# A change to a kernel

A Trainium2 kernel in raw Bass. Each change is traced through the code before it is run; then its result is given, and at the end why.

## The inputs

The reference program's inputs, by name, type and shape:

~~~text
x: float32 [32, 128, 128]
ctx_1024: float32 [32, 128, 128]
L0_xattn_Wq: float32 [128, 128]
L0_xattn_bq: float32 [128]
L0_xattn_Wk: float32 [128, 128]
L0_xattn_bk: float32 [128]
L0_xattn_Wv: float32 [128, 128]
L0_xattn_bv: float32 [128]
L0_xattn_Wo: float32 [128, 128]
L0_xattn_bo: float32 [128]
L0_ffn_conf_w: float32 [8, 128]
L0_ffn_conf_b: float32 [8]
L0_ffn_gate_w: float32 [8, 512, 128]
L0_ffn_up_w: float32 [8, 512, 128]
L0_ffn_down_w: float32 [8, 128, 512]
L0_ffn_wealth: float32 [8]
~~~

## The kernel

This version passes the check below. Parts that the changes do not touch are left out, as marked.

~~~python
import math
from contextlib import ExitStack
import concourse.bass as bass
from concourse import mybir
ALU = mybir.AluOpType
ACT = mybir.ActivationFunctionType
AX_X = mybir.AxisListType.X
F32 = mybir.dt.float32
F16 = mybir.dt.float16
BF16 = mybir.dt.bfloat16
U32 = mybir.dt.uint32
I32 = mybir.dt.int32
P = 128
WSCALE = 64.0
# ... lines 15 to 17 left out
def attention_moe_kernel(nc, x_tok, ctx_t, qk_pack, vo_pack, w_pack, out_tok):
    L, NB, D = x_tok.shape
    E, _, I3 = w_pack.shape
    I = I3 // 3
    H, HD = 16, D // 16
    UB = 4
    UNITS = NB // UB
# ... lines 25 to 27 left out
    RG = 4
# ... lines 29 to 49 left out
    with ExitStack() as ctx:
        def sb(name, shape, dt=F32):
            return ctx.enter_context(nc.sbuf_tensor(name, shape, dt))
        def sem(name):
            return ctx.enter_context(nc.semaphore(name))
# ... lines 55 to 72 left out
        bq_one, bk_one = sb("bq_one", [P, 1]), sb("bk_one", [P, 1])
# ... lines 74 to 110 left out
        chosen = sb("chosen", [P, UB, E], BF16)
        chosen_sum = sb("chosen_sum", [P, E])
# ... lines 113 to 118 stand in the diff
        rows_to = [sb(f"rows_to{i}", [P, TOP, UB], U32) for i in range(2)]
        pair_id = sb("pair_id", [P, UB, TOP], U32)
# ... lines 121 to 154 left out
        w_raw = [sb(f"w_raw{i}", [P, 3, I]) for i in range(2)]
        W = 3 * IC * P
        w_hi = sb("w_hi", [P, E * W], F16)
        w_lo = sb("w_lo", [P, E * W], F16)
        METAS = 8
# ... lines 160 to 163 left out
        silu_warm = sb("silu_warm", [P, 1])
# ... lines 165 to 185 left out
        low_banks = [ctx.enter_context(nc.psum_tensor(f"bank{i}", [P, 512], F32)) for i in range(2)]
        scores4 = ctx.enter_context(nc.psum_tensor("scores4", [P, RG, 512], F32))
        high_banks = [ctx.enter_context(nc.psum_tensor(f"bank{i}", [P, 512], F32)) for i in range(6, 8)]
        bank = [b[:] for b in low_banks] + [scores4[:, r, :] for r in range(RG)] + [b[:] for b in high_banks]
# ... lines 190 to 196 left out
        w_loaded = [sem(f"w_loaded{i}") for i in range(2)]
# ... lines 198 to 214 left out
        scores_ps = sem("scores_ps")
        diag_done = sem("diag_done")
        off_done = sem("off_done")
# ... lines 218 to 254 left out
        pad_at_done = sem("pad_at_done")
        full_ps = sem("full_ps")
# ... lines 257 to 263 stand in the diff
        gate_ps = sem("gate_ps")
        up_ps = sem("up_ps")
# ... lines 266 to 272 left out
        y_loaded = [sem(f"y_loaded{i}") for i in range(UNITS)]
        sum_done = sem("sum_done")
# ... lines 275 to 288 stand in the diff
                step(i, i % 4)
        def size(i):
            return 1 if isinstance(i, int) and i >= PAIRS else TB
# ... lines 292 to 309 left out
        def first(u):
            return isinstance(u, int) and u == 0
        def last(u):
            return isinstance(u, int) and u == UNITS - 1
        @block.sync
        def _(sp):
            def load_unit(u, par):
                if not (isinstance(u, int) and u < 2):
                    sp.wait_ge(x_loaded[par], 16 * ((u - par) // 2) if isinstance(u, int) else 16 * (u // 2))
                sp.dma_start(x_all[:, bass.ds(u * UB, UB), :], x_tok[:, bass.ds(u * UB, UB), :]).then_inc(x_loaded[par], 16)
                if not (isinstance(u, int) and u < 2):
                    sp.wait_ge(v_ps, 2 * (u - 1))
# ... lines 322 to 329 stand in the diff
            sp.dma_start(vo_s[:], vo_pack).then_inc(const_loaded, 16)
            load_w(0, 0)
# ... lines 332 to 336 left out
            sp.wait_ge(const_made, N_MADE)
            pad_rows = pad_row[:].unsqueeze(1).to_broadcast([P, TB, ROW])
            sp.dma_start(by_expert[E * REGION:E * REGION + TT, :].rearrange("(s p) r -> p s r", s=TB), pad_rows).then_inc(padded, 16)
            def pad():
                sp.wait_ge(pad_at_done, 1)
                for e in range(E):
                    at = sp.value_load(pad_at[0:1, e:e + 1], min_val=e * REGION, max_val=e * REGION + NT)
                    sp.dma_start(by_expert[bass.ds(at, TT), :].rearrange("(s p) r -> p s r", s=TB), pad_rows).then_inc(padded, 16)
            def load_tile(i, k):
                if i == 0:
                    sp.wait_ge(full_table, FULL_TABLE)
                    for rows in dispatched:
                        sp.wait_ge(rows, 16 * UB * TOP * FULL_UNITS // 2)
                if i == FULL - 3:
                    pad()
                if i == FULL:
                    sp.wait_ge(padded, 16 * (E + 1))
                    sp.wait_ge(table, ROWS_AT)
                    for rows in dispatched:
                        sp.wait_ge(rows, 16 * NB * TOP // 2)
                at = sp.value_load(row_at[0:1, bass.ds(i, 1)], min_val=0, max_val=E * REGION)
                if at_least(i, 4):
                    sp.wait_ge(up_ps, blocks(i - 3))
                if at_least(i, METAS):
                    sp.wait_ge(y_stored[k], meta_free(i))
                sp.dma_start_transpose(xgT[:, k, :, 0:size(i) * P], by_expert_halves[bass.ds(at, size(i) * P), 0:2 * D]).then_inc(xgT_loaded[k], 16)
                sp.dma_start(row_meta[:, i % METAS, 0:size(i)], by_expert[bass.ds(at, size(i) * P), D:D + 2].rearrange("(s p) r -> p s r", s=size(i))).then_inc(meta_loaded[i % METAS], 16)
            SINGLE_AT = FULL + 1
            def load_single(j):
                if j == 0:
                    sp.wait_ge(table, TABLE)
                    sp.wait_ge(av_done, UB * UNITS)
                col = sp.value_load(cols_at[0:1, 1 + PAIRS + j:2 + PAIRS + j], min_val=0, max_val=(E - 1) * 3 * I)
                held = single_w[j]
                sp.dma_start(held[:, 0:W1], w_hi[:, bass.ds(col, W1)]).then_inc(single_loaded[j], 16)
# ... lines 372 to 383 left out
            for u in range(UNITS):
                sp.wait_ge(out_done, u + 1)
                sp.dma_start(out_tok[:, bass.ds(u * UB, UB), :], x_all[:, bass.ds(u * UB, UB), :]).then_inc(stored, 16)
            sp.wait_ge(stored, 16 * UNITS)
        @block.gpsimd
        def _(pool):
            n_made = [0]
            def made(ins):
                ins.then_inc(const_made, 1)
                n_made[0] += 1
                pool.wait_ge(const_made, n_made[0])
            def rstd(mv_done, mv, ve, nm, ve_done, rs, rs_done, shift, shift_done, u):
                pool.wait_ge(mv_done, UB * (u + 1))
                pool.tensor_tensor(nm[:], zero[:], mv[:, :, 0], ALU.subtract).then_inc(ve_done, 1)
# ... lines 398 to 401 left out
                pool.tensor_tensor(shift[:], nm[:], rs[:], ALU.mult).then_inc(shift_done, 1)
            def front(u):
                if u == 1:
                    pool.wait_ge(xhat_done, UB)
                rstd(mv1_done, mv1, ve1, nm1, ve1_done, rstd1, rstd1_done, shift1, shift1_done, u)
            def tail(u):
                rstd(mv2_done, mv2, ve2, nm2, ve2_done, rstd2, rstd2_done, shift2, shift2_done, u)
            def tail_rows(u, par):
                pool.wait_ge(row_hi_done, u + 1)
                for s in range(TOP):
                    pool.tensor_tensor(row_halves[par][:, :, s, D:2 * D], x2hat[par][:], row_halves[par][:, :, s, 0:D], ALU.subtract).then_inc(row_lo_done, 1)
                if not first(u):
                    pool.wait_ge(id_next, u)
                pool.tensor_tensor(row_ids[par][:, :, :, D + 1], pair_id[:], unit_start[:], ALU.add).then_inc(row_id_done, 1)
            def dispatch(u, batches):
                if 0 in batches:
                    rows_ready(u)
                for b in batches:
                    for s in range(TOP):
                        scatter(u, b, s)
# ... lines 422 to 424 left out
            def rows_ready(u):
                pool.wait_ge(row_lo_done, TOP * (u + 1))
                pool.wait_ge(weights_done, TOP * (u + 1))
# ... lines 428 to 443 stand in the diff
                    scatter(u - 2, 0, 1)
                    pool.wait_ge(x2T_copied, u)
# ... lines 446 to 451 left out
                    scatter(u - 2, 2, 1)
                    pool.wait_ge(off_done, UB * u + 4)
# ... lines 454 to 461 stand in the diff
            made(pool.memset(eps[:], EPS))
            made(pool.memset(seed_bias[:], SEED_BIAS))
            made(pool.memset(half_one[:], 0.5))
            made(pool.memset(half_scale[:], 0.5 / WSCALE))
            made(pool.memset(zero[:], 0.0))
            made(pool.memset(causal[:], 1.0))
            for half in range(2):
                rows = slice(half * CH, half * CH + CH)
                made(pool.affine_select(causal[rows, :], causal[rows, :], [[1, CH]], ALU.is_ge, 0.0, base=0, channel_multiplier=-1))
            ones_h = ones[:, 0:H].rearrange("p (r j) -> p r j", r=RG)
            made(pool.affine_select(headsel[:], ones_h, [[-4 * HD, RG], [-HD, 4]], ALU.is_ge, 0.0, base=0, channel_multiplier=1))
            made(pool.affine_select(headsel[:], headsel[:], [[4 * HD, RG], [HD, 4]], ALU.is_ge, 0.0, base=HD - 1, channel_multiplier=-1))
# ... lines 474 to 479 stand in the diff
            made(pool.iota(full_no[:], [[TB, FULL]], base=0, channel_multiplier=0, allow_small_or_imprecise_dtypes=True))
            made(pool.memset(taken_to[:], 0.0))
            made(pool.iota(block_at[:, 0:LATER_PAIRS], [[TB, LATER_PAIRS]], base=0, channel_multiplier=0, allow_small_or_imprecise_dtypes=True))
# ... lines 483 to 488 left out
            made(pool.memset(before[:], 0.0))
            made(pool.memset(unit_ids[:], TOP * UT))
            made(pool.memset(unit_start[:], 0))
# ... lines 492 to 508 stand in the diff
                    dispatch(UNITS - 1, [i - 5])
# ... lines 510 to 518 stand in the diff
                                   ACT.Identity, bias=shift[:, b:b + 1], scale=rs[:, b:b + 1]).then_inc(done, 1)
            def front_norm(u):
                act.wait_ge(shift1_done, u + 1)
                if not first(u):
                    act.wait_ge(xT_ps, u)
                norm(xhat, u, rstd1, shift1, xhat_done)
            def tail_norm(u, par):
                act.wait_ge(shift2_done, u + 1)
                if u >= 2:
                    act.wait_ge(row_lo_done, TOP * (u - 1))
                norm(x2hat[par], u, rstd2, shift2, x2hat_done)
            def front_copy_x(u):
                act.wait_ge(xT_ps, u + 1)
                act.activation(xT[:], bank[0][:], ACT.Copy).then_inc(xT_copied, 1)
            def front_neg(u, m):
                ps, ready, bneg = ((bank[1], k_ps, bk_neg), (bank[0], q_ps, bq_neg))[m]
                act.wait_ge(ready, u + 1)
                act.activation(expn[:, m, :], ps[:], ACT.Relu, bias=bneg[:], scale=-1.0).then_inc(neg_done, 1)
            def front_exp(u, m):
                act.wait_ge(neg_done, 2 * u + m + 1)
                act.activation(expn[:, m, :], expn[:, m, :], ACT.Exp, scale=-1.0).then_inc(exp_done, 1)
            def front_keys(u, par, js):
                act.wait_ge(qk_done, 2 * u + 1)
                if not (isinstance(u, int) and u < 2):
                    act.wait_ge(scores_ps, UB * (u - 1))
                for j in js:
                    act.activation(Kexp[par][:, :, j, :], kT[:].rearrange("p (c s) -> p c s", s=CH), ACT.Copy,
                                   scale=headmask[:, j:j + 1]).then_inc(kexp_done, 1)
            def z_seed(u):
                act.wait_ge(z_done, UB * (u + 1))
                if first(u):
                    act.wait_ge(const_made, N_EARLY)
                else:
                    act.wait_ge(rz_done, u)
                act.activation(zinv[:], Z[:].bitcast(I32), ACT.Exp, bias=seed_bias[:], scale=SEED_SCALE).then_inc(zseed_done, 1)
            def z_series(u):
                act.wait_ge(zerr_done, u + 1)
                act.activation(zser[:], Z[:], ACT.Square, bias=1.0).then_inc(zsq_done, 1)
                act.wait_ge(zsq_done, u + 1)
                act.activation(zser[:], zser[:], ACT.Square, bias=half_one[:]).then_inc(zser_done, 1)
            def off_scores(u, b):
                act.wait_ge(scores_ps, UB * u + b + 1)
                if b >= 2 or not first(u):
                    act.wait_ge(av_done, UB * u + b - 1)
                act.activation(Pm[:, b % 2, :, CH:L].rearrange("p (r j) t -> p r j t", r=RG),
                               score_groups[:, :, :, CH:L], ACT.Copy).then_inc(off_done, 1)
            def tail_x2(u, par):
                act.wait_ge(x2T_ps, u + 1)
                act.activation(x2T[:], tail_bank(u), ACT.Copy).then_inc(x2T_copied, 1)
            def tail_rows(u, par):
                act.wait_ge(x2hat_done, UB * (u + 1))
                if u >= 2:
                    act.wait_ge(dispatched[par], 16 * UB * TOP * (u // 2))
                act.activation(row_halves[par][:, :, :, 0:D], x2hat[par][:].unsqueeze(2).to_broadcast([P, UB, TOP, D]), ACT.Copy).then_inc(row_hi_done, 1)
            def tail_tanh1(u):
                act.wait_ge(lg_ps, u + 1)
                act.activation(conf_t[:], tail_bank(u)[:, 0:UB * E].rearrange("p (b e) -> p b e", b=UB), ACT.Tanh, scale=0.5).then_inc(lg_tanh, 1)
            def tail_tanh2(u):
                act.wait_ge(vdiff_done, u + 1)
                if not first(u):
                    act.wait_ge(weights_done, TOP * u)
                act.activation(vtanh[:], vdiff[:], ACT.Tanh, scale=0.5).then_inc(vtanh_done, 1)
            def tail_weights(u, par):
                act.wait_ge(vtanh_done, u + 1)
                for s, sign in enumerate((-1.0, 1.0)):
                    act.activation(token_rows[par][:, :, s, D], vtanh[:], ACT.Identity, bias=half_scale[:],
# ... lines 585 to 623 stand in the diff
            act.wait_ge(const_dve, 5)
            front_neg(0, 0)
            front_copy_x(0)
            front_exp(0, 0)
# ... lines 628 to 634 stand in the diff
                if at_least(i, 4):
                    act.wait_ge(y_stored[kk], stored_before(i))
                for s in range(size(i)):
                    act.activation(y_sb[:, kk, s, :], bank[6 + kk % 2][:, s * P:(s + 1) * P], ACT.Copy,
                                   scale=row_meta[:, i % METAS, s, 0:1]).then_inc(y_done, 1)
            def silu_of(i, q):
# ... lines 641 to 645 left out
                act.activation(silu[:, slot, :], bank[slot], ACT.Silu, scale=1.0 / WSCALE).then_inc(silu_done, 1)
            def high(i, k, q):
# ... lines 648 to 651 left out
                act.activation(hid_hi[:, k % 2, slot, :], hid[:, slot, :], ACT.Copy).then_inc(hi_done, 1)
            def tile_step(i, k):
# ... lines 654 to 666 left out
                if i == 2:
                    tail_x2(UNITS - 1, (UNITS - 1) % 2)
                if i == 3:
                    tail_rows(UNITS - 1, (UNITS - 1) % 2)
# ... lines 671 to 677 stand in the diff
            def stats(u, st, st_done):
                for b in range(UB):
                    dve.bn_stats(st[:, b, :], x_all[:, bass.ds(u * UB + b, 1), :].rearrange("p o d -> p (o d)")).then_inc(st_done, 1)
# ... lines 681 to 693 left out
            def tail_stats(u):
                dve.wait_ge(x1_done, u + 1)
                carry(2)
                stats(u, stats2, stats2_done)
            def tail_aggregate(u):
                dve.wait_ge(stats2_done, UB * (u + 1))
                carry(3)
                aggregate(mv2, stats2, mv2_done)
            def elu_k(u, par):
                dve.wait_ge(exp_done, 2 * u + 1)
                dve.scalar_tensor_tensor(kT[:], bank[1][:], bk_one[:], expn[:, 0, :], ALU.add, ALU.max).then_inc(qk_done, 1)
            def elu_q(u, par):
                dve.wait_ge(exp_done, 2 * u + 2)
                dve.scalar_tensor_tensor(qT[par][:], bank[0][:], bq_one[:], expn[:, 1, :], ALU.add, ALU.max).then_inc(qk_done, 1)
            def front_v(u, par):
# ... lines 709 to 717 left out
            def front_z(u, par):
                if not first(u):
                    dve.wait_ge(o_done, u)
                for b in range(UB):
                    cols = slice(b * L, (b + 1) * L)
                    dve.tensor_tensor_scan(Z[:, cols], ones[:], qT[par][:, cols], 0.0, ALU.mult, ALU.subtract).then_inc(z_done, 1)
            def front_zerr(u):
                dve.wait_ge(zseed_done, u + 1)
                dve.tensor_tensor(Z[:], Z[:], zinv[:], ALU.mult).then_inc(zerr_done, 1)
            def front_rz(u):
                dve.wait_ge(zerr_done, u + 1)
                dve.scalar_tensor_tensor(zinv[:], Z[:], 2.0, zinv[:], ALU.add, ALU.mult).then_inc(zlin_done, 1)
                dve.wait_ge(zlin_done, u + 1)
# ... lines 731 to 737 stand in the diff
                    dve.tensor_tensor(Pm[:, b % 2, :, at:at + CH].rearrange("p (r j) t -> p r j t", r=RG),
                                      score_groups[:, :, :, at:at + CH],
                                      causal[:].unsqueeze(1).unsqueeze(1).to_broadcast([P, RG, 2, CH]), ALU.mult).then_inc(diag_done, 1)
            def tail_o(u, par):
                dve.wait_ge(av_done, UB * (u + 1))
                dve.wait_ge(rz_done, u + 1)
                dve.tensor_tensor(oT[:], bank[6][:], Z[:], ALU.mult).then_inc(o_done, 1)
            def tail_x1(u):
                dve.wait_ge(ao_ps, u + 1)
                xu = x_all[:, bass.ds(u * UB, UB), :]
                dve.tensor_tensor(xu, tail_bank(u).rearrange("p (b d) -> p b d", b=UB), xu, ALU.add).then_inc(x1_done, 1)
            def tail_bids(u):
# ... lines 750 to 752 left out
                dve.scalar_tensor_tensor(bids[:], conf_t[:], 1.0, wealth_half[:].unsqueeze(1).to_broadcast([P, UB, E]),
                                         ALU.add, ALU.mult).then_inc(router, 1)
# ... lines 755 to 759 left out
                dve.tensor_tensor(vdiff[:], top[:, :, 1], top[:, :, 0], ALU.subtract).then_inc(vdiff_done, 1)
            def tail_choose(u):
# ... lines 762 to 773 left out
            def tail_place(u):
# ... lines 775 to 779 left out
                dve.tensor_tensor(place[:], hot[:], rank[:].unsqueeze(1).to_broadcast([P, TOP, UB, E]), ALU.mult).then_inc(placing, 1)
                dve.tensor_tensor(before[:], before[:], chosen_sum[:], ALU.add).then_inc(before_done, 1)
                dve.wait_ge(placing, 3 * u + 3)
                if u >= 2:
# ... lines 784 to 793 stand in the diff
                n_full[0] += 1
                dve.wait_ge(full_table, n_full[0])
            row_bits = P.bit_length() - 1
            def full_segments():
                dve.wait_ge(full_ps, 1)
                full_entry(dve.tensor_copy(full_u[:], bank[0][0:1, 0:E]))
                full_entry(dve.tensor_scalar(full_u[:], full_u[:], row_bits + 1, 1, ALU.logical_shift_right, ALU.logical_shift_left))
                full_entry(dve.tensor_copy(full[:], full_u[:]))
                full_entry(dve.tensor_tensor_scan(full_to[:], ones[0:1, 0:E], full[:], 0.0, ALU.mult, ALU.add))
                full_entry(dve.tensor_scalar(full_step[:], full[:], float(-P), float(REGION), ALU.mult, ALU.add))
            def full_tiles():
# ... lines 805 to 843 left out
            def table_columns():
# ... lines 845 to 848 left out
                entry(dve.tensor_scalar(cols_at[:, 1 + FULL:1 + TILES], tile_col[:], float((E - 1) * 3 * I), None, ALU.min))
                assert n_table[0] == TABLE, n_table[0]
# ... lines 851 to 882 stand in the diff
                    tail_choose(u - 1)
                mask_scores(u, 3)
# ... lines 885 to 890 stand in the diff
                    dve.tensor_scalar(Kexp[0][:, :, j, :], kT[:].rearrange("p (c s) -> p c s", s=CH), headmask[:, j:j + 1], None,
                                      ALU.mult).then_inc(kexp_done, 1)
# ... lines 893 to 896 left out
            for b_c, b_n, b_1 in ((bk_c, bk_neg, bk_one), (bq_c, bq_neg, bq_one)):
                dve.tensor_scalar(b_n[:], b_c, -1.0, None, ALU.mult).then_inc(const_dve, 1)
# ... lines 899 to 908 left out
            elu_q(0, 0)
            dve.wait_ge(const_loaded, 16)
# ... lines 911 to 918 stand in the diff
                dve.wait_ge(up_ps, step + 1)
                if at_least(i, 1):
                    dve.wait_ge(lo_done, step - 1)
                dve.scalar_tensor_tensor(hid[:, slot, :], bank[2 + slot], 1.0 / WSCALE, silu[:, slot, :],
                                         ALU.mult, ALU.mult).then_inc(hid_done, 1)
            def low(i, k, q):
                slot = half_slot(i, q)
# ... lines 926 to 936 stand in the diff
                        tail_bids(UNITS - 1)
                if i == 0:
                    tail_stats(UNITS - 1)
# ... lines 940 to 962 left out
        def _(pe):
            def front_transpose_x(u):
                pe.wait_ge(xhat_done, UB * (u + 1))
                if not first(u):
                    pe.wait_ge(vexp_done, 4 * u + 4)
                for b in range(UB):
                    ins = pe.transpose(bank[0][:, b * L:(b + 1) * L], xhat[:, b, :], ident[:])
                ins.then_inc(xT_ps, 1)
            def front_project_k(u, par):
                if u < 2:
                    pe.wait_ge(ctx_loaded[par], 16)
                else:
                    pe.wait_ge(vexp_done, 4 * u + 2)
                pe.matmul(bank[1], Wk_s, cT[par][:], start=True, stop=True).then_inc(k_ps, 1)
            def front_project_q(u):
                pe.wait_ge(xT_copied, u + 1)
                pe.matmul(bank[0], Wq_s, xT[:], start=True, stop=True).then_inc(q_ps, 1)
# ... lines 980 to 990 left out
            def scores(u, par, b):
                if b == 0:
                    pe.wait_ge(kexp_done, 4 * (u + 1))
# ... lines 994 to 999 stand in the diff
                        at, n = (0, L) if h == 0 else (L, CH)
                        for r in range(RG):
                            rows = slice(32 * r, 32 * r + 32)
                            ins = pe.matmul(scores4[:, r, j * SPAN + at:j * SPAN + at + n], Kexp[par][rows, c, 2 * j:2 * j + 2, :],
                                            qT[par][rows, c * CH:c * CH + n], start=(j == 0 and h == 0), stop=True, skip_group_check=True)
                ins.then_inc(scores_ps, 1)
            def values(u, par, b):
                if b == 0:
                    pe.wait_ge(vexp_done, 4 * (u + 1))
# ... lines 1009 to 1014 stand in the diff
                    for j in range(2):
                        for r in range(RG):
                            ins = pe.matmul(bank[6][32 * r:32 * r + 32, c * CH:c * CH + n], Vexp[par][:, c, 2 * r:2 * r + 2, :].rearrange("p g k -> p (g k)")[:, 16 * j:16 * j + 32],
                                            Pm[:, b % 2, 2 * r + j, at:at + n],
                                            start=(b == 0 and h == 0 and j == 0), stop=(h == 1 and j == 1), skip_group_check=True)
                ins.then_inc(av_done, 1)
            def full_count():
# ... lines 1022 to 1028 stand in the diff
                pe.wait_ge(o_done, u + 1)
                for b in range(UB):
                    ins = pe.matmul(tail_bank(u)[:, b * P:(b + 1) * P], oT[:, b * L:(b + 1) * L], Wo_s, start=False, stop=True, skip_group_check=True)
                ins.then_inc(ao_ps, 1)
            def tail_x2(u, par):
                pe.wait_ge(x2hat_done, UB * (u + 1))
                for b in range(UB):
                    ins = pe.transpose(tail_bank(u)[:, b * L:(b + 1) * L], x2hat[par][:, b, :], ident[:])
                ins.then_inc(x2T_ps, 1)
            def tail_logits(u):
# ... lines 1039 to 1044 left out
            def tail_rank(u):
# ... lines 1046 to 1050 left out
                for b in range(UB - 1):
                    pe.matmul(ps[:, (b + 1) * E:].rearrange("p (n e) -> p n e", e=E), ones_b[:],
# ... lines 1053 to 1075 stand in the diff
                if not first(u):
                    tail_logits(u - 1)
                scores(u, par, 3)
                if u < UNITS - 2:
                    front_values(u + 2, par, 0)
                values(u, par, 2)
                if not first(u):
                    tail_rank(u - 1)
# ... lines 1084 to 1091 stand in the diff
            pe.wait_ge(qk_loaded, 16)
            front_project_k(0, 0)
            pe.wait_ge(const_loaded, 16)
            front_values(0, 0, 0)
            front_transpose_x(0)
            front_project_q(0)
            front_values(0, 0, 1)
# ... lines 1099 to 1105 stand in the diff
            def weights_of(i, col, at):
                if i < PAIRS:
                    return w_hi[:, bass.ds(col + at, P)], w_lo[:, bass.ds(col + at, P)]
                held = single_w[i - PAIRS]
                return held[:, at:at + P], held[:, W1 + at:W1 + at + P]
            def gate_up(i, k, col):
# ... lines 1112 to 1117 left out
                for q in range(size(i)):
# ... lines 1119 to 1121 left out
                    for m, ready in ((0, gate_ps), (1, up_ps)):
                        for c in range(per):
                            ps = bank[2 * m + slot][:, c * n:(c + 1) * n]
                            high, low = weights_of(i, col, m * I + (q * per + c) * P)
# ... lines 1126 to 1129 left out
            def down(i, k, col):
# ... lines 1131 to 1136 left out
                for c in range(IC):
                    if c % per == 0:
                        pe.wait_ge(lo_done, blocks(i) + c // per + 1)
                    high, low = weights_of(i, col, 2 * I + c * P)
# ... lines 1141 to 1148 left out
            def load_cols(i, n):
                _, cols = nc.values_load_multi_w_load_instructions(
# ... lines 1151 to 1153 left out
            def tile_steps(i, n):
                cols = load_cols(i, n)
                for j in range(n):
# ... lines 1157 to 1163 stand in the diff
                        down(i + j - 1, (k - 1) % 4, cols[j])
                    if i + j == 2:
                        tail_x2(UNITS - 1, (UNITS - 1) % 2)
# ... lines 1167 to 1170 left out
                return cols[n]
            def single_step(i, col):
                gate_up(i, i % 4, None)
# ... lines 1174 to 1180 stand in the diff
                if i == FULL:
                    pe.wait_ge(table, TABLE)
# ... lines 1183 to 1186 left out
def kernel(**inputs):
# ... lines 1188 to 1197 left out
    experts, _, inner = down.shape
# ... lines 1199 to 1217 left out
~~~

## The check

Each version is built for the chip and then run in the instruction-level simulator with its race detector on. The run must end, and the outputs must be finite and agree with the reference within bounds. A version can fail by a data race, a semaphore race, a deadlock, NaN or inf, wrong values, a read of memory that it has not written, or a refusal by the build. The simulator fills memory that was never written with NaN and refuses most reads of bytes that still belong to an earlier tile.

## Change 1, to the kernel above

~~~diff
--- before.py
+++ after.py
@@ -113,6 +113,7 @@
         before = sb("before", [P, E], BF16)
         earlier = sb("earlier", [P, P], BF16)
         ones_b = sb("ones_b", [P, P], BF16)
+        zeros_b = sb("zeros_b", [P, P], BF16)
         region = sb("region", [P, E])
         rank = sb("rank", [P, UB, E])
         place = sb("place", [P, TOP, UB, E])
@@ -257,7 +258,9 @@
         full_table = sem("full_table")
         table = sem("table")
         whi_done = sem("whi_done")
-        wlo_done = sem("wlo_done")
+        wx_done = sem("wx_done")
+        wlo_pool = sem("wlo_pool")
+        wlo_dve = sem("wlo_dve")
         xgT_loaded = [sem(f"xgT_loaded{i}") for i in range(4)]
         meta_loaded = [sem(f"meta_loaded{i}") for i in range(METAS)]
         single_loaded = [sem(f"single_loaded{j}") for j in range(SINGLES)]
@@ -275,14 +278,15 @@
         out_done = sem("out_done")
         stored = sem("stored")
         block = ctx.enter_context(nc.Block())
+        POOL_LOWS = 3
         FULL_TABLE = 11
         TABLE = 22
         ROWS_AT = 19
         ROUTER = 8
         N_EARLY = 13
-        N_MADE = 33
-        def units(engine, body):
-            for u in range(UNITS):
+        N_MADE = 34
+        def units(engine, body, n=UNITS):
+            for u in range(n):
                 body(u, u % 2)
         def tiles(engine, step, ahead=0):
             for i in range(TILES + ahead):
@@ -322,8 +326,10 @@
                     sp.wait_ge(k_ps, u - 1)
                 sp.dma_start(cT[par][:], ctx_t[:, bass.ds(u * NCH, NCH), :]).then_inc(ctx_loaded[par], 16)
             def load_w(u, par):
-                if not (isinstance(u, int) and u < 2):
-                    sp.wait_ge(wlo_done, 3 * (u - 1))
+                if 2 <= u < 2 + POOL_LOWS:
+                    sp.wait_ge(wlo_pool, 3 * (u - 1))
+                elif u >= 2:
+                    sp.wait_ge(wlo_dve, 3 * (u - 1 - POOL_LOWS))
                 sp.dma_start(w_raw[par][:], w_pack[bass.ds(u, 1), :, :].rearrange("o p (m i) -> p (o m) i", m=3)).then_inc(w_loaded[par], 16)
             load_unit(0, 0)
             sp.dma_start(qk_s[:], qk_pack).then_inc(qk_loaded, 16)
@@ -428,16 +434,29 @@
                 pool.wait_ge(rows_to_done, u + 1)
                 pool.wait_ge(row_id_done, u + 1)
                 pool.tensor_tensor(unit_start[:], unit_start[:], unit_ids[:], ALU.add).then_inc(id_next, 1)
+            def low(x, m):
+                pool.wait_ge(whi_done, 3 * x + m + 1)
+                cols = slice(x * (3 * I) + m * I, x * (3 * I) + (m + 1) * I)
+                pool.tensor_scalar(w_raw[x % 2][:, m, :], w_raw[x % 2][:, m, :], WSCALE, None, ALU.mult).then_inc(wx_done, 1)
+                pool.wait_ge(wx_done, 3 * x + m + 1)
+                pool.tensor_tensor(w_lo[:, cols], w_raw[x % 2][:, m, :], w_hi[:, cols], ALU.subtract).then_inc(wlo_pool, 1)
             def body(u, par):
-                if not last(u):
-                    front(u + 1)
+                front(u + 1)
+                if first(u):
+                    for m in range(3):
+                        low(0, m)
+                    for m in range(2):
+                        low(1, m)
+                if u == 1:
+                    low(1, 2)
                 if u >= 2:
                     tail_rows(u - 2, par)
-                if last(u):
-                    dispatch(u - 2, [0, 1])
                 if not first(u):
                     tail(u - 1)
-                if u >= 2 and not last(u):
+                if u == 1:
+                    for m in range(3):
+                        low(2, m)
+                if u >= 2:
                     rows_ready(u - 2)
                     scatter(u - 2, 0, 0)
                     pool.wait_ge(off_done, UB * u + 3)
@@ -454,8 +473,14 @@
                     scatter(u - 2, 3, 0)
                     pool.wait_ge(av_done, UB * u + 4)
                     scatter(u - 2, 3, 1)
-                elif u >= 2:
-                    dispatch(u - 2, [2, 3])
+            def last_body(u, par):
+                tail_rows(u - 2, par)
+                dispatch(u - 2, [0, 1])
+                tail(u - 1)
+                dispatch(u - 2, [2, 3])
+                tail_rows(u - 1, 1 - par)
+                tail(u)
+                dispatch(u - 1, [0, 1])
             made(pool.memset(ones[:], 1.0))
             made(pool.affine_select(ident[:], ones[:], [[1, P]], ALU.is_equal, 0.0, base=0, channel_multiplier=-1))
             made(pool.memset(minus_half[:], -0.5))
@@ -474,6 +499,7 @@
             front(0)
             made(pool.iota(iota8[:], [[1, E]], base=0, channel_multiplier=0, allow_small_or_imprecise_dtypes=True))
             made(pool.memset(ones_b[:], 1.0))
+            made(pool.memset(zeros_b[:], 0.0))
             made(pool.affine_select(earlier[:], ones_b[:], [[1, P]], ALU.is_gt, 0.0, base=0, channel_multiplier=-1))
             made(pool.iota(region[:], [[REGION, E]], base=0, channel_multiplier=0, allow_small_or_imprecise_dtypes=True))
             made(pool.iota(pair_id[:], [[TOP * L, UB], [1, TOP]], base=0, channel_multiplier=TOP))
@@ -492,17 +518,16 @@
             made(pool.memset(pad_row[:], 0.0))
             made(pool.memset(pad_row[:, D + 1:D + 2], FAR))
             made(pool.tensor_copy(pad_row[:, D + 1:D + 2].bitcast(U32), pad_row[:, D + 1:D + 2]))
-            units(pool, body)
-            tail_rows(UNITS - 2, (UNITS - 2) % 2)
-            dispatch(UNITS - 2, range(UB - 1))
-            tail(UNITS - 1)
-            dispatch(UNITS - 2, range(UB - 1, UB))
+            units(pool, body, UNITS - 1)
+            last_body(UNITS - 1, (UNITS - 1) % 2)
             def tile_step(i, k):
                 pool.wait_ge(y_done, blocks(i + 1))
                 for s in range(size(i)):
                     pool.indirect_dma_start(by_token, bass.IndirectOffsetOnAxis(ap=row_number[:, i % METAS, s, 1:2], axis=0),
                                             y_sb[:, k, s, :], None, bounds_check=NT * TOP - 1,
                                             oob_is_err=False).then_inc(y_stored[k], 16)
+                if i < 2:
+                    dispatch(UNITS - 2, [2 + i])
                 if i == 2:
                     tail_rows(UNITS - 1, (UNITS - 1) % 2)
                 if 5 <= i < 5 + UB:
@@ -510,9 +535,11 @@
             tiles(pool, tile_step)
         @block.scalar
         def _(act):
-            def weights(u, par, m):
-                act.wait_ge(w_loaded[par], 16 * (u // 2) + 16)
-                act.activation(w_hi[:, bass.ds(u * (3 * I) + m * I, I)], w_raw[par][:, m, :], ACT.Copy, scale=WSCALE).then_inc(whi_done, 1)
+            def weights(x):
+                act.wait_ge(w_loaded[x % 2], 16 * (x // 2) + 16)
+                for m in range(3):
+                    act.activation(w_hi[:, x * (3 * I) + m * I:x * (3 * I) + (m + 1) * I], w_raw[x % 2][:, m, :], ACT.Copy,
+                                   scale=WSCALE).then_inc(whi_done, 1)
             def norm(dst, u, rs, shift, done):
                 for b in range(UB):
                     act.activation(dst[:, b, :], x_all[:, bass.ds(u * UB + b, 1), :].rearrange("p o d -> p (o d)"),
@@ -585,39 +612,49 @@
                                    scale=sign * 0.5 / WSCALE).then_inc(weights_done, 1)
             def body(u, par):
                 off_scores(u, 0)
-                for m in range(3):
-                    weights(u, par, m)
-                if not last(u):
-                    front_neg(u + 1, 0)
-                    front_exp(u + 1, 0)
-                    front_norm(u + 1)
+                if u == 1:
+                    weights(2)
+                elif u >= 2:
+                    weights(u + 1)
+                front_neg(u + 1, 0)
+                front_exp(u + 1, 0)
+                front_norm(u + 1)
                 off_scores(u, 1)
-                if not last(u):
-                    front_keys(u + 1, 1 - par, range(2))
-                    front_copy_x(u + 1)
-                if last(u):
-                    off_scores(u, 2)
+                front_keys(u + 1, 1 - par, range(2))
+                front_copy_x(u + 1)
                 if not first(u):
                     tail_norm(u - 1, 1 - par)
-                if not last(u):
-                    off_scores(u, 2)
-                if not last(u):
-                    front_neg(u + 1, 1)
+                off_scores(u, 2)
+                front_neg(u + 1, 1)
                 if not first(u):
                     tail_x2(u - 1, 1 - par)
-                if not last(u):
-                    front_exp(u + 1, 1)
+                front_exp(u + 1, 1)
                 z_seed(u)
                 if not first(u):
                     tail_tanh1(u - 1)
-                if not last(u):
-                    front_keys(u + 1, 1 - par, range(2, 4))
+                front_keys(u + 1, 1 - par, range(2, 4))
                 off_scores(u, 3)
                 z_series(u)
                 if not first(u):
                     tail_tanh2(u - 1)
                     tail_rows(u - 1, 1 - par)
                     tail_weights(u - 1, 1 - par)
+                if first(u):
+                    weights(1)
+            def last_body(u, par):
+                off_scores(u, 0)
+                off_scores(u, 1)
+                z_seed(u)
+                off_scores(u, 2)
+                tail_norm(u - 1, 1 - par)
+                act.activation(silu_warm[:], bq_one[:], ACT.Silu)
+                off_scores(u, 3)
+                tail_x2(u - 1, 1 - par)
+                z_series(u)
+                tail_rows(u - 1, 1 - par)
+                tail_tanh1(u - 1)
+                tail_tanh2(u - 1)
+                tail_weights(u - 1, 1 - par)
             act.wait_ge(const_made, 1)
             act.activation(exp_warm[:], ones[:, 0:1], ACT.Exp)
             front_norm(0)
@@ -628,7 +665,9 @@
             front_neg(0, 1)
             front_exp(0, 1)
             front_keys(0, 0, range(1))
-            units(act, body)
+            weights(0)
+            units(act, body, UNITS - 1)
+            last_body(UNITS - 1, (UNITS - 1) % 2)
             def results(i, kk):
                 act.wait_ge(y_ps, i + 1)
                 act.wait_ge(meta_loaded[i % METAS], 16 * (i // METAS) + 16)
@@ -671,7 +710,6 @@
                 if i == 4:
                     tail_tanh2(UNITS - 1)
                     tail_weights(UNITS - 1, (UNITS - 1) % 2)
-            act.activation(silu_warm[:], bq_one[:], ACT.Silu)
             tiles(act, tile_step, 1)
         @block.vector
         def _(dve):
@@ -731,7 +769,7 @@
                 dve.wait_ge(zser_done, u + 1)
                 dve.scalar_tensor_tensor(Z[:], zser[:], 0.75, zinv[:], ALU.add, ALU.mult).then_inc(rz_done, 1)
             def mask_scores(u, b):
-                dve.wait_ge(off_done, UB * u + b + 1)
+                dve.wait_ge(scores_ps, UB * u + b + 1)
                 if b >= 2 or not first(u):
                     dve.wait_ge(av_done, UB * u + b - 1)
                 for at in (0, L):
@@ -784,10 +822,11 @@
                     dve.wait_ge(dispatched[u % 2], 16 * UB * TOP * (u // 2))
                 with nc.allow_low_precision(reason="a row's number is a whole number, exact in any of the types"):
                     dve.tensor_reduce(rows_to[u % 2][:], place[:], AX_X, ALU.add).then_inc(rows_to_done, 1)
-            def weights(u, par, m):
-                dve.wait_ge(whi_done, 3 * u + m + 1)
-                cols = bass.ds(u * (3 * I) + m * I, I)
-                dve.scalar_tensor_tensor(w_lo[:, cols], w_raw[par][:, m, :], WSCALE, w_hi[:, cols], ALU.mult, ALU.subtract).then_inc(wlo_done, 1)
+            def weights(x):
+                for m in range(3):
+                    dve.wait_ge(whi_done, 3 * x + m + 1)
+                    cols = slice(x * (3 * I) + m * I, x * (3 * I) + (m + 1) * I)
+                    dve.scalar_tensor_tensor(w_lo[:, cols], w_raw[x % 2][:, m, :], WSCALE, w_hi[:, cols], ALU.mult, ALU.subtract).then_inc(wlo_dve, 1)
             n_full = [0]
             def full_entry(ins):
                 ins.then_inc(full_table, 1)
@@ -851,32 +890,24 @@
             def body(u, par):
                 if not first(u):
                     tail_o(u - 1, 1 - par)
-                if last(u):
-                    full_segments()
                 if first(u):
                     mask_scores(u, 0)
-                elif not last(u):
+                else:
                     front_stats(u + 1, 1 - par)
                     front_aggregate(u + 1)
-                if not last(u):
-                    front_v(u + 1, 1 - par)
+                front_v(u + 1, 1 - par)
                 if not first(u):
                     mask_scores(u, 0)
-                if last(u):
-                    full_tiles()
-                if not first(u):
                     tail_x1(u - 1)
                     tail_stats(u - 1)
                     tail_aggregate(u - 1)
-                if not last(u):
-                    elu_k(u + 1, 1 - par)
+                elu_k(u + 1, 1 - par)
                 mask_scores(u, 1)
                 front_z(u, par)
-                for m in range(3):
-                    weights(u, par, m)
+                if u + 1 >= POOL_LOWS:
+                    weights(u + 1)
                 mask_scores(u, 2)
-                if not last(u):
-                    elu_q(u + 1, 1 - par)
+                elu_q(u + 1, 1 - par)
                 front_zerr(u)
                 if not first(u):
                     tail_bids(u - 1)
@@ -885,6 +916,23 @@
                 front_rz(u)
                 if not first(u):
                     tail_place(u - 1)
+            def last_body(u, par):
+                tail_o(u - 1, 1 - par)
+                full_segments()
+                mask_scores(u, 0)
+                tail_x1(u - 1)
+                tail_stats(u - 1)
+                tail_aggregate(u - 1)
+                mask_scores(u, 1)
+                front_z(u, par)
+                full_tiles()
+                mask_scores(u, 2)
+                front_zerr(u)
+                mask_scores(u, 3)
+                front_rz(u)
+                tail_o(u, par)
+                tail_bids(u - 1)
+                tail_choose(u - 1)
             def first_keys(js):
                 dve.wait_ge(qk_done, 1)
                 for j in js:
@@ -911,8 +959,8 @@
             dve.tensor_scalar(wealth_half[:], wealth_b, 0.5, None, ALU.mult).then_inc(const_dve, 1)
             front_v(0, 0)
             dve.wait_ge(const_made, N_MADE)
-            units(dve, body)
-            tail_o(UNITS - 1, (UNITS - 1) % 2)
+            units(dve, body, UNITS - 1)
+            last_body(UNITS - 1, (UNITS - 1) % 2)
             def hidden(i, k, q):
                 step, slot = blocks(i) + q, half_slot(i, q)
                 dve.wait_ge(silu_done, step + 1)
@@ -926,11 +974,13 @@
                 dve.wait_ge(hi_done, blocks(i) + q + 1)
                 dve.tensor_tensor(hid_lo[:, k % 2, slot, :], hid[:, slot, :], hid_hi[:, k % 2, slot, :], ALU.subtract).then_inc(lo_done, 1)
             def tile_step(i, k):
+                if i == 0:
+                    tail_x1(UNITS - 1)
                 hidden(i, k, 0)
+                if i == 0:
+                    tail_place(UNITS - 2)
                 if size(i) == TB:
                     hidden(i, k, 1)
-                if i == 0:
-                    tail_x1(UNITS - 1)
                 for q in range(size(i)):
                     low(i, k, q)
                     if i == 4 and q == 0:
@@ -994,6 +1044,7 @@
                     pe.wait_ge(qk_done, 2 * (u + 1))
                 if b >= 1 or not first(u):
                     pe.wait_ge(diag_done, 2 * (UB * u + b))
+                    pe.wait_ge(off_done, UB * u + b)
                 for j in range(2):
                     for h in range(2):
                         c = 2 * b + h
@@ -1009,6 +1060,7 @@
                     if not first(u):
                         pe.wait_ge(o_done, u)
                 pe.wait_ge(diag_done, 2 * (UB * u + b + 1))
+                pe.wait_ge(off_done, UB * u + b + 1)
                 for h in range(2):
                     c = 2 * b + h
                     at, n = (0, L) if h == 0 else (L, CH)
@@ -1022,7 +1074,7 @@
                 pe.wait_ge(before_done, FULL_UNITS)
                 pe.matmul(bank[0][:, 0:E], ones_b[:], before[:], start=True, stop=True).then_inc(full_ps, 1)
             def tail_out(u):
-                if not first(u):
+                if not first(u) and not last(u):
                     pe.wait_ge(rows_to_done, u)
                 pe.matmul(tail_bank(u).rearrange("p (b d) -> p b d", b=UB), ones[0:1, :], bo_b[0:1, :].unsqueeze(1).to_broadcast([1, UB, P]),
                           start=True, stop=False, skip_group_check=True)
@@ -1053,23 +1105,21 @@
                               chosen[:, b:b + 1, :].to_broadcast([P, UB - 1 - b, E]), start=False, stop=False, skip_group_check=True)
                 pe.matmul(ps.rearrange("p (b e) -> p b e", b=UB), ones_b[:], before[:].unsqueeze(1).to_broadcast([P, UB, E]),
                           start=False, stop=True, skip_group_check=True).then_inc(rank_ps, 1)
+            def fill(n):
+                for _ in range(n):
+                    pe.matmul(bank[1][:, 0:P], ones_b[:], zeros_b[:], start=True, stop=True)
             def body(u, par):
-                if last(u):
-                    full_count()
                 if not first(u):
                     tail_out(u - 1)
-                if not last(u):
-                    front_project_k(u + 1, 1 - par)
+                front_project_k(u + 1, 1 - par)
                 if first(u):
                     front_values(1, 1, 0)
                     front_values(1, 1, 1)
                 scores(u, par, 1)
                 values(u, par, 0)
-                if not last(u):
-                    front_transpose_x(u + 1)
+                front_transpose_x(u + 1)
                 scores(u, par, 2)
-                if not last(u):
-                    front_project_q(u + 1)
+                front_project_q(u + 1)
                 if not first(u):
                     tail_x2(u - 1, 1 - par)
                 values(u, par, 1)
@@ -1084,8 +1134,26 @@
                 if u < UNITS - 2:
                     front_values(u + 2, par, 1)
                 values(u, par, 3)
-                if not last(u):
-                    scores(u + 1, 1 - par, 0)
+                scores(u + 1, 1 - par, 0)
+            def last_body(u, par):
+                full_count()
+                tail_out(u - 1)
+                scores(u, par, 1)
+                values(u, par, 0)
+                fill(16)
+                scores(u, par, 2)
+                fill(8)
+                values(u, par, 1)
+                fill(16)
+                scores(u, par, 3)
+                tail_x2(u - 1, 1 - par)
+                values(u, par, 2)
+                fill(16)
+                tail_logits(u - 1)
+                values(u, par, 3)
+                fill(16)
+                tail_out(u)
+                fill(24)
             pe.wait_ge(const_made, 2)
             for _ in range(8):
                 pe.matmul(bank[5][:, 0:P], ident[:], ident[:], start=True, stop=True)
@@ -1099,7 +1167,8 @@
             scores(0, 0, 0)
             pe.wait_ge(const_dve, 5)
             pe.wait_ge(const_made, N_MADE)
-            units(pe, body)
+            units(pe, body, UNITS - 1)
+            last_body(UNITS - 1, (UNITS - 1) % 2)
             def all_count():
                 pe.wait_ge(before_done, UNITS)
                 pe.matmul(tail_bank(UNITS - 1)[:, 96:96 + E], ones_b[:], before[:], start=True, stop=True).then_inc(count_ps, 1)
@@ -1157,7 +1226,7 @@
                     k = j % 4
                     gate_up(i + j, k, cols[1 + j])
                     if i + j == 0:
-                        tail_out(UNITS - 1)
+                        tail_rank(UNITS - 2)
                     if i + j == 6:
                         tail_rank(UNITS - 1)
                     if at_least(i + j, 1):
@@ -1174,7 +1243,8 @@
                 down(i - 1, (i - 1) % 4, col)
             TURN = 8
             assert FULL % TURN == 0
-            pe.wait_ge(wlo_done, 3 * E)
+            pe.wait_ge(wlo_pool, 3 * POOL_LOWS)
+            pe.wait_ge(wlo_dve, 3 * (E - POOL_LOWS))
             pe.wait_ge(full_table, FULL_TABLE)
             col = None
             for i in range(0, PAIRS, TURN):
~~~

### Trace

1. The hunks, in order.
- SBUF `zeros_b` [P, P] BF16 is added, with a Pool memset; `N_MADE` 33 to 34.
- `wlo_done` becomes `wx_done`, `wlo_pool`, `wlo_dve`; `POOL_LOWS = 3`; `units` takes a count.
- SP `load_w`: reload of `w_raw[par]` waits on `wlo_pool` or `wlo_dve`.
- Pool: new `low(x, m)` scales `w_raw` in place and writes `w_lo` for experts 0 to 2; new `last_body`; `dispatch(UNITS - 2, [2 + i])` moves into `tile_step`.
- ACT: `weights(x)` runs one unit earlier; new `last_body` holds the `silu_warm` activation.
- DVE `mask_scores`: wait changes from `off_done` to `scores_ps`; touches `score_groups` (PSUM) and `Pm`.
- DVE: `weights(x)` for experts 3 and up; new `last_body`; `tail_x1` and `tail_place(UNITS - 2)` move in `tile_step`.
- PE `scores` and `values`: waits on `off_done` added.
- PE `tail_out`: wait on `rows_to_done` dropped for the last unit.
- PE: `fill` writes `bank[1][:, 0:P]`; new `last_body`; `tail_rank(UNITS - 2)` moves to tile 0; final waits on `wlo_pool` and `wlo_dve`.

2. `N_MADE`. One `made` is added and the constant rises by one. It sits after `front(0)`, so it leaves the early count `N_EARLY` alone. PE waits `pe.wait_ge(const_made, N_MADE)` before `units`, so `zeros_b` is written before the first `fill`. Closed.

3. `mask_scores`, what the old wait ordered. ACT's `off_scores(u, b)` waits `act.wait_ge(scores_ps, UB * u + b + 1)` and then reads `score_groups[:, :, :, CH:L]`, incrementing `off_done` on completion. The old DVE line `dve.wait_ge(off_done, UB * u + b + 1)` started DVE's reads of `score_groups[:, :, :, at:at + CH]` only after that ACT read had ended. The new line is `dve.wait_ge(scores_ps, UB * u + b + 1)`, the same semaphore and value that ACT waits on.

4. Which memory is `score_groups`? Its definition is left out. It is read after `scores_ps`, whose matmuls write `scores4[:, r, j * SPAN + at:...]`, and both readers rearrange their output as `p r j t` with r = RG = 4, so it is a view of `scores4`. That tensor is [P, 4, 512] F32: 2 KiB per r, banks 2 to 5. Each ACT read and each DVE read takes all r and all partitions, so both touch all four banks in every quadrant. Columns differ: ACT CH:L, DVE 0:CH and L:L+CH within each j span.

5. First trip, u = 0, b = 0. PE runs `scores(0, 0, 0)` and `scores_ps` reaches 1.
- ACT: `body(0)` opens with `off_scores(0, 0)`; it waits `scores_ps >= 1`; the `av_done` wait is skipped as b < 2 and `first(u)`.
- DVE: `body(0)` opens with `mask_scores(0, 0)`; it waits `scores_ps >= 1`; `av_done` is skipped likewise.
Does anything earlier on DVE wait on something ACT does after `off_scores(0, 0)`? DVE's printed prologue waits are `exp_done >= 2` (ACT prologue), `const_loaded`, `const_made`, and those in `front_v(0, 0)`, whose body is left out but which precedes `scores`-dependent work. In the other direction, ACT's waits before `off_scores(0, 0)` are on PE, Pool, `qk_done`, `const_dve` and `w_loaded[0]`; none is `diag_done`. No printed line orders the two reads.

6. Is a read against a read in disjoint columns a fault? The Trainium skill, "PSUM — Partial Sum Buffer", states that any two different engines on one bank and quadrant at once raise `PSUM_COLLISION`, ScalarE read with VectorE read included, whether the bytes are the same or disjoint columns, and that guarding must go by bank and quadrant, not by address. The pair in step 5 is therefore a PSUM bank conflict.

7. A middle trip, u = 2, b = 1. ACT waits `scores_ps >= 10`, `av_done >= 8`; DVE waits the same two values. DVE's preceding `elu_k(3)` waits `exp_done >= 7`, from `front_exp(3, 0)`, which ACT issues before `off_scores(2, 1)`. Unordered again. In `last_body`, DVE's `mask_scores(u, 0)` follows `tail_o` and `full_segments`, which wait on `av_done`, `rz_done` and `full_ps`; no link to `off_scores(u, 0)`. The conflict recurs on the last unit.

8. Do the new PE waits close it? `scores` adds `off_done >= UB * u + b`, and `values` adds `off_done >= UB * u + b + 1`. For `scores(0, par, 1)`: `diag_done >= 2`, `off_done >= 1`, so both readers end before PE overwrites the banks. For `values(0, par, 0)`: `diag_done >= 2`, `off_done >= 1`, so all of `Pm[:, 0]` is written. These restore PE's ordering only; ACT and DVE stay unordered against each other.

9. Weights. Pool `low(0, 0)` waits `whi_done >= 1`, so ACT's read of `w_raw[0][:, 0, :]` has ended before the in-place scale; `wx_done >= 1` orders the subtract. Pool runs experts 0, 1, 2 in order, 9 increments, matching `3 * POOL_LOWS`. Reloads: `load_w(2)` waits `wlo_pool >= 3`, `load_w(3)` 6, `load_w(4)` 9, `load_w(5)` `wlo_dve >= 3` (expert 3). Each is the last reader of that slot. DVE covers experts 3 to UNITS − 1; `3 * (E - 3)` is met when UNITS = E, the equality the old per-unit `weights` with `3 * E` implied. All operands are SBUF, legal for Pool.

10. Deadlock through the weights? Pool `body(0)` does `front(1)`, then needs `whi_done >= 5`, from `weights(1)` at the end of ACT's `body(0)`, which needs only `shift1_done >= 2` from Pool, already given. ACT `body(1)` starts with `weights(2)`, needing `load_w(2)`, which needs `wlo_pool >= 3` from Pool `body(0)`. No cycle there. The SP lines that order the later `load_w` calls are left out.

11. `fill`. It writes `bank[1]`, last read in print by `front_neg(7, 0)`-style ACT reads and `elu_k(UNITS - 1)`; PE's `scores(UNITS - 1, ., 0)` waited `qk_done >= 2 * UNITS`, which follows both. Whether `front_values` or `tail_bank` use `bank[1]` is left out. The fills carry no increment, and the first silu or gate use of the bank is in left-out lines.

12. Dropped wait in `tail_out(UNITS - 1)`. Its bank write now precedes `tail_rank(UNITS - 2)`. `tail_bank` is left out; with a bank per parity the earlier wait `rows_to_done >= UNITS - 2` covers the previous user. The printed lines do not decide this.

13. `tail_place(UNITS - 2)` now follows `hidden(0, k, 0)` and precedes `low`; PE issues `tail_rank(UNITS - 2)` after `gate_up(0)` and before any `down`. Pool's `last_body` dispatch waits for `rows_to_done >= UNITS - 1` from there, after `tail(u)`, whose statistics DVE issues in tile 0. Pool's `tail(u)` waits `mv2_done`, from `tail_aggregate(UNITS - 1)` (position left out), after `tail_stats` at i == 0; DVE's tile 0 needs nothing from Pool's later work in print. No cycle is shown.

14. Weighing. The unordered ACT and DVE reads of banks 2 to 5 lack an ordering on every schedule and are met at unit 0, batch 0, before the weight reloads, the last bodies and the tile loop. The open points of steps 11 and 12 come much later and are only possible. The forecast is a data race in the form of a PSUM bank conflict between `off_scores(0, 0)` and `mask_scores(0, 0)`.

Verdict before the run: it fails with a data race (chance of passing: 8 in 100).

### Result

The version failed with a data race.

~~~text
PsumBankConflict: PSUM bank conflict (core 0): Activation READ(scores4) and the earlier DVE READ(scores4) both use PSUM bank 2, partitions 0-31, and nothing orders them: the earlier instruction is DVE instruction #39 and engine Activation is only synchronized with DVE instructions through #32.
Prior Instruction I-3275 : DVE TensorTensor out=[dt.float32@Pm_set+128:[[3072, 128], [192, 8], [1, 64]]] in=[dt.float32@scores4_set+128:[[2048, 128], [512, 4], [192, 2], [1, 64]], dt.float32@causal_set:[[64, 128], [0, 4], [0, 2], [1, 64]]] op=AluOpType.mult  update:S[diag_done]++1
Current Instruction I-2121 : ACT Activation wait:S[scores_ps]>=1 out=[dt.float32@Pm_set+64:[[3072, 128], [192, 8], [1, 64]]] in=[dt.float32@scores4_set+64:[[2048, 128], [512, 4], [192, 2], [1, 64]], 0, 1, 0] func=ActivationFunctionType.Copy  update:S[off_done]++1
~~~

## Trying a fix

Steps 3 to 6 found this fault: I-3275, the DVE read in `mask_scores(0, 0)`, and I-2121, the ACT read in `off_scores(0, 0)` waiting `scores_ps >= 1`, share bank 2, partitions 0-31, unordered. Waiting on `off_done` restores their order; the new PE waits stay.

~~~diff
--- before.py
+++ after.py
@@ -770,5 +770,5 @@
                 dve.scalar_tensor_tensor(Z[:], zser[:], 0.75, zinv[:], ALU.add, ALU.mult).then_inc(rz_done, 1)
             def mask_scores(u, b):
-                dve.wait_ge(scores_ps, UB * u + b + 1)
+                dve.wait_ge(off_done, UB * u + b + 1)
                 if b >= 2 or not first(u):
                     dve.wait_ge(av_done, UB * u + b - 1)
~~~

Each DVE read now follows the ACT read of the same batch, and PE waits for both before the next ACT read. The counts stay as they were. In both bodies ACT reaches each `off_scores(u, b)` without needing a later `mask_scores(u, b)`, so no cycle appears. The risk is a second fault that the early stop hid, in the fills of `bank[1]`, the last unit's bank or the moved tail steps, whose surroundings are partly left out. Chance of passing: 77 in 100.

The patched version passed the check.

The pass confirms that the restored wait ends the conflict in the simulator and that no further fault shows there; the patched version was not run on a chip. It cures the fault, giving up one line of the change and the overlap of the two reads of `scores4`. The new `off_done` waits in `scores` and `values` are now redundant: their `diag_done` waits already follow `off_done`.

## Why change 1 failed

The deciding rule comes from the Trainium skill, "PSUM — Partial Sum Buffer": two engines may not use one bank and quadrant at once, reads against reads and disjoint columns included. Before the change, `dve.wait_ge(off_done, UB * u + b + 1)` protected the pair. A chip would be harmed when the reads overlap: the page reports error status 1004 and wrong data for colliding readers (not run here).

The trace in hindsight. Step 5 decided it, with the rule of step 6. Its lists of waits are short by two: DVE's `dve.wait_ge(qk_done, 1)` in `first_keys` and ACT's wait on `neg_done` in `front_exp`. Each waits on its own engine's work, so neither orders the two reads. Step 7 holds: at u = 2, b = 1 `not first(u)` is true, so both engines take the `av_done >= 8` wait. Step 10 is false in "ACT `body(1)` starts with `weights(2)`": `off_scores(1, 0)` comes first; and its "needs only `shift1_done >= 2` from Pool" passes over the `const_made` wait of `z_seed(0)`. The patched version keeps these lines and its run ended. Step 11 is false in "the first silu or gate use of the bank is in left-out lines": the uses are printed, `ps = bank[2 * m + slot][:, c * n:(c + 1) * n]` with m = 0 for the gate and `bank[slot]` in `silu_of`, though lines around them are left out. Its "`front_neg(7, 0)`" takes UNITS to be 8, which is not printed; the call is `front_neg(UNITS - 1, 0)`. Step 4 inferred `score_groups` from its printed uses, its definition being left out; the message confirms `scores4`. Steps 5, 11, 12 and 13 rested partly on left-out bodies. The patched version keeps `fill`, the dropped `rows_to_done` wait and the moved `tail_place`, so those doubts close for the simulator only.

To carry over. When a wait is moved upstream so that two engines start on the same semaphore, check whether both touch one PSUM bank and quadrant: the old wait may have been the only order between them, and disjoint columns or read-only access do not excuse it.
